# A change to a kernel

A Trainium2 kernel in Tile. Each change is traced through the code before it is run; then its result is given, and at the end why.

## The inputs

From the reference program:

~~~python
kernel_name = 'mk_metaformer_d2_conv_nchw128_0a6681'
~~~

The reference program's inputs, by name, type and shape:

~~~text
x: float32 [2, 128, 64, 64]
L0_conv_b1_offw: float32 [2, 128, 1, 1]
L0_conv_b1_offb: float32 [2]
L0_conv_b1_modw: float32 [1, 128, 1, 1]
L0_conv_b1_modb: float32 [1]
L0_conv_b1_regw: float32 [256, 128, 1, 1]
L0_conv_b1_gng: float32 [256]
L0_conv_b1_gnb: float32 [256]
L0_conv_b2_offw: float32 [2, 128, 1, 1]
L0_conv_b2_offb: float32 [2]
L0_conv_b2_modw: float32 [1, 128, 1, 1]
L0_conv_b2_modb: float32 [1]
L0_conv_b2_regw: float32 [256, 128, 1, 1]
L0_conv_b2_gng: float32 [256]
L0_conv_b2_gnb: float32 [256]
L0_conv_b3_offw: float32 [18, 128, 3, 3]
L0_conv_b3_offb: float32 [18]
L0_conv_b3_modw: float32 [9, 128, 3, 3]
L0_conv_b3_modb: float32 [9]
L0_conv_b3_regw: float32 [256, 128, 3, 3]
L0_conv_b3_gng: float32 [256]
L0_conv_b3_gnb: float32 [256]
L0_conv_b4_offw: float32 [98, 128, 7, 7]
L0_conv_b4_offb: float32 [98]
L0_conv_b4_modw: float32 [49, 128, 7, 7]
L0_conv_b4_modb: float32 [49]
L0_conv_b4_regw: float32 [256, 128, 7, 7]
L0_conv_b4_gng: float32 [256]
L0_conv_b4_gnb: float32 [256]
L0_conv_pool_w: float32 [256, 128, 1, 1]
L0_conv_pool_gng: float32 [256]
L0_conv_pool_gnb: float32 [256]
L0_conv_fuse_w: float32 [128, 1280, 1, 1]
L0_conv_fuse_gng: float32 [128]
L0_conv_fuse_gnb: float32 [128]
L0_ffn_router_w: float32 [128, 8]
L0_ffn_router_b: float32 [8]
L0_ffn_expert_w: float32 [8, 128, 128]
L0_ffn_expert_b: float32 [8, 128]
L1_conv_in_proj_w: float32 [512, 128]
L1_conv_dwconv_w: float32 [512, 1, 5, 5]
L1_conv_conv1d_w: float32 [256, 1, 4]
L1_conv_conv1d_b: float32 [256]
L1_conv_x_proj_w: float32 [40, 256]
L1_conv_dt_proj_w: float32 [256, 8]
L1_conv_dt_proj_b: float32 [256]
L1_conv_A_log: float32 [256, 16]
L1_conv_D: float32 [256]
L1_conv_out_proj_w: float32 [128, 256]
L1_conv_ca_fc1_w: float32 [16, 256]
L1_conv_ca_fc2_w: float32 [256, 16]
L1_conv_sa_conv_w: float32 [1, 2, 7]
L1_ffn_gate_w: float32 [64, 128]
L1_ffn_gate_b: float32 [64]
L1_ffn_weight1: float32 [64, 129, 512]
L1_ffn_weight2: float32 [64, 513, 128]
~~~

## The kernel

This version passes the check below. Parts that the changes do not touch are left out, as marked.

~~~python
import functools
from collections import deque
from contextlib import ExitStack
from itertools import chain
import concourse.bass as bass
import concourse.tile as tile
from concourse import mybir
from concourse._compat import with_exitstack
F32 = mybir.dt.float32
I32 = mybir.dt.int32
AF = mybir.ActivationFunctionType
ALU = mybir.AluOpType
AX = mybir.AxisListType
PSUM = bass.MemoryType.PSUM
ET = mybir.EngineType
DRAM = bass.MemoryType.DRAM
P = 128
B = 2
C = 128
H = W = 64
N = H * W
NT = N // P
GT = 4
OT = 2
# ... lines 25 to 27 left out
NG = NT // GT
BRANCH = [(1, 0), (1, 0), (3, 1), (7, 3)]
TAPS = [(j, ky, kx, p) for j, (k, p) in enumerate(BRANCH) for ky in range(k) for kx in range(k)]
NTAP = len(TAPS)
FIRST = [0, 1, 2, 11]
NO = 3 * NTAP
TW = H + 3
E0 = 8
E1 = 64
HID = 512
DS = 16
LC = 512
# ... lines 40 to 55 left out
class Env:
    def __init__(self, tc, ctx, d):
        self.tc, self.nc, self.d = tc, tc.nc, d
        cp = ctx.enter_context(tc.tile_pool(name="const", bufs=1))
        nc = self.nc
        self.ident = cp.tile([P, P], F32, name="ident")
        nc.sync.dma_start(out=self.ident, in_=d["c_ident"])
        self.gm16 = cp.tile([P, P], F32, name="gm16")
        nc.scalar.dma_start(out=self.gm16, in_=d["c_gm16"])
        self.gm8 = cp.tile([P, P], F32, name="gm8")
        nc.scalar.dma_start(out=self.gm8, in_=d["c_gm8"])
        self.zero = cp.tile([P, 512], F32, name="zero")
        nc.vector.memset(self.zero, 0.0)
# ... lines 69 to 74 left out
def token_norm_gen(env, pool, tag, src, dst, eps):
    nc = env.nc
    st = pool.tile([P, GT, 6], F32, name=tag + "_st", tag=tag + "_st")
    mv = pool.tile([P, GT, 2], F32, name=tag + "_mv", tag=tag + "_mv")
    rs = pool.tile([P, GT], F32, name=tag + "_rs", tag=tag + "_rs")
    for j in range(GT):
        nc.vector.bn_stats(st[:, j, :], src[:, j, :])
        nc.vector.bn_aggr(mv[:, j, :], st[:, j, :])
    yield from rstd_gen(nc, rs, mv[:, :, 1], eps)
    for j in range(GT):
        nc.vector.tensor_scalar(
            dst[:, j, :], src[:, j, :], mv[:, j, 0:1], rs[:, j : j + 1], ALU.subtract, ALU.mult
        )
    yield
def token_norm(*args):
    for _ in token_norm_gen(*args):
        pass
def transpose4(nc, ident, ps, srcs):
    for j, s in enumerate(srcs):
        nc.tensor.transpose(ps[:, j, :], s, ident)
def group_coefs_gen(env, pool, pp, mv, gamma, beta, gm, k, eps, tag):
    nc = env.nc
    new = lambda t: pool.tile([P, k], F32, name=f"{tag}_{t}", tag=f"{tag}_{t}")
    m, v, mg, d, sc, sh = (new(t) for t in ("m", "v", "mg", "d", "sc", "sh"))
# ... lines 99 to 101 left out
    for _ in range(4):
# ... lines 103 to 105 left out
    nc.vector.tensor_tensor(d, d, d, ALU.mult)
    nc.vector.tensor_tensor(d, d, mv[:, :, 1], ALU.add)
    nc.tensor.matmul(ps[:, 1, :], gm, d, start=True, stop=True)
    for _ in range(4):
# ... lines 110 to 113 left out
    nc.vector.tensor_tensor(sc, v, gamma, ALU.mult)
    nc.vector.tensor_tensor(d, mg, sc, ALU.mult)
    nc.vector.tensor_tensor(sh, beta, d, ALU.subtract)
    return sc, sh
class Side:
    def __init__(self):
        self.todo = deque()
    def add(self, *gens):
        self.todo.extend(gens)
    def step(self):
        while self.todo:
            try:
                return next(self.todo[0]) or SMALL
            except StopIteration:
                self.todo.popleft()
        return 0.0
    def drain(self):
        while self.todo:
            self.step()
def mixed(gens, n):
    todo, live = deque(gens), deque()
    while todo or live:
        if todo and len(live) < n:
            live.append(todo.popleft())
        gen = live.popleft()
        try:
            weight = next(gen)
            live.append(gen)
# ... lines 142 to 154 stand in the diff
        self.gn = wp.tile([P, 2, 10], F32, name="gn")
        self.gnf = wp.tile([P, 2], F32, name="gnf")
        self.stats = [wp.tile([P, 8, NG, 6], F32, name=f"stats{b}") for b in range(B)]
        self.xm = [wp.tile([P, 1], F32, name=f"xm{b}") for b in range(B)]
        self.table = [self.dp.tile([TW * TW, 4 * C], F32, name=f"table{b}", tag=f"table{b}") for b in range(B)]
        self.yd = [self.dp.tile([8, P, N], F32, name=f"yd{b}", tag=f"yd{b}") for b in range(B)]
        self.xp = [self.dp.tile([P, H + 6, W + 6], F32, name=f"xp{b}", tag=f"xp{b}") for b in range(B)]
        self.fd = [self.dp.tile([P, N], F32, name=f"fd{b}", tag=f"fd{b}") for b in range(B)]
        dram = lambda name, shape, dt: self.dp.tile(shape, dt, name=name, tag=name)
        self.w4d = {(1, g): dram(f"w4d{g}", [P, GT, NTAP, 4], F32) for g in range(NG)}
        self.idxd = {(1, g): dram(f"idxd{g}", [P, GT, NTAP], I32) for g in range(NG)}
        self.normed = set()
    def open_offsets(self, pool):
        wp = pool("l0a", 1)
        self.wa = wp.tile([P, 5, 10, 147], F32, name="wa")
        self.wb = wp.tile([P, 5, 5, 147], F32, name="wb")
        self.wc = wp.tile([P, 5, 5, NO], F32, name="wc")
        self.obias = wp.tile([P, NO], F32, name="obias")
        self.base = wp.tile([P, 4, NTAP], F32, name="base")
        self.xd = wp.tile([P, 3, XR, XC], F32, name="xd")
        self.yd0 = wp.tile([P, 3, 7, XC], F32, name="yd0")
        self.yd1 = wp.tile([P, 3, 6, XC], F32, name="yd1")
        self.padc = [wp.tile([P, 8, W + 6], F32, name=f"padc{i}") for i in range(2)]
        self.xsum = wp.tile([P, NG], F32, name="xsum")
        self.sp = pool("l0n", 1)
        self.op = pool("l0o", 1)
    def load_weights(self):
# ... lines 182 to 190 left out
        for r, at in ((0, 0), (2, 26)):
# ... lines 192 to 196 left out
        base, row = d["c_base"], OT * 2 * NTAP
        for il in range(4):
            own = self.base[il * 32 : (il + 1) * 32]
            at = base.offset + (il % 2) * 2 * NTAP
            load(own[:, 0:2, :], bass.AP(base.tensor, at, [[0, 32], [W * row, 2], [1, NTAP]]))
            at = base.offset + NTAP
            load(own[:, 2:4, :], bass.AP(base.tensor, at, [[2 * row, 32], [row, 2], [1, NTAP]]))
# ... lines 204 to 226 left out
        self.env.nc.sync.dma_start(out=self.regw[c], in_=self.env.d["regw"][:, c * CH : (c + 1) * CH, :])
    def zero_table(self, b):
        nc, z = self.env.nc, self.env.zero
        flat = self.table[b].rearrange("r e -> (r e)")
        n = TW * 4 * C // P
        for y in (0, TW - 2):
            to = flat[y * P * n : (y + 2) * P * n].rearrange("(t p n) -> p t n", t=2, p=P)
            nc.sync.dma_start(out=to, in_=z[:, :n].unsqueeze(1).to_broadcast([P, 2, n]))
        yield
        to = bass.AP(flat.tensor, flat.offset + (2 * TW - 2) * 4 * C, [[TW * 4 * C, H], [4 * C, 4], [1, 4 * C]])
        nc.sync.dma_start(out=to, in_=z[:H, :].unsqueeze(1).to_broadcast([H, 4, 4 * C]))
        yield
        for y in (0, 3 + H):
            nc.sync.dma_start(
                out=self.xp[b][:, y : y + 3, :], in_=z[:, : 3 * (W + 6)].rearrange("p (y x) -> p y x", y=3)
            )
    def norm(self, b, pp, tag):
        yield from self.zero_table(b)
        yield from mixed([self.norm_group(b, g, self.sp, pp, tag, slack=2) for g in range(NG)], 2)
        yield from self.norm_end(b)
    def norm_group(self, b, g, sp, pp, tag, xc=None, xn=None, slack=0):
        env, nc = self.env, self.env.nc
        tab = self.table[b].rearrange("(y x) e -> y x e", x=TW)
        xp = self.xp[b]
        if xc is None:
            xc = sp.tile([P, 512], F32, name=f"xc{g % 2}")
# ... lines 253 to 255 left out
        pt = pp.tile([P, GT, P], F32, name="nrm_pt", tag=tag)
        transpose4(nc, env.ident, pt, [xc[:, j * P : (j + 1) * P] for j in range(GT)])
        if xn is None:
            xn = sp.tile([P, GT, C], F32, name=f"xn{g % 2}")
        nc.scalar.copy(xn, pt)
        for _ in range(2 + slack):
            yield
        yield from token_norm_gen(env, sp, f"n0{g % 2}" if slack else "n0", xn, xn, 1e-6)
        pb = pp.tile([P, GT, P], F32, name="pad_pt", tag=tag)
        transpose4(nc, env.ident, pb, [xn[:, j, :] for j in range(GT)])
        at = self.padc[g % 2][:, :, 3 : 3 + W]
# ... lines 267 to 277 left out
        for _ in range(2 + slack):
# ... lines 279 to 281 left out
    def norm_end(self, b):
        nc = self.env.nc
        xm = self.xm[b]
# ... lines 285 to 288 left out
    def offset_stream(self, runs, ahead=None):
        nc = self.env.nc
        arith = iter(())
        todo = deque()
        def piece():
            nonlocal arith
            if todo:
                wait, fs = todo[0]
                if wait:
                    todo[0] = wait - 1, fs
# ... lines 299 to 307 left out
        for b, g, dst in runs:
# ... lines 309 to 322 left out
            run = {}
# ... lines 324 to 326 left out
            for fill in FILLS:
                self.p_f.rotate(-1)
                po = self.p_f[0].tile([P, 2, NO], F32, name="po")
# ... lines 330 to 345 left out
        for _ in arith:
# ... lines 347 to 350 left out
        self.env.nc.sync.dma_start(out=stage, in_=self.xp[b][:, y0 : y0 + XR, :])
# ... lines 352 to 378 left out
    def products(self, po, name, wins):
# ... lines 380 to 392 left out
        taps.sort(key=lambda t: -rank(*t[2:]))
        todo = []
# ... lines 395 to 408 left out
    def combine(self, fill, po, run, g, idx, w4, store):
        nc = self.env.nc
        two = lambda ap: ap.unsqueeze(1).to_broadcast([P, 2, NO])
        add = lambda out, x, y: nc.vector.tensor_tensor(out, x, y, ALU.add)
# ... lines 413 to 416 left out
        def new(other):
            run["raw"] = self.op.tile([P, OT, NO], F32, name="raw")
            add(run["raw"], run["to"], two(other))
        def first():
            run["to"] = self.op.tile([P, OT, NO], F32, name="to")
# ... lines 422 to 436 left out
    def corners(self, y0, py, raw, idx, w4, store):
        nc, sp = self.env.nc, self.op
        yxm = sp.tile([P, 3, OT, NTAP], F32, name="yxm")
        for i, (k, _) in enumerate(BRANCH):
# ... lines 441 to 475 left out
        row = sp.tile([P, n], F32, name="row")
# ... lines 477 to 500 left out
    def run(self, build, after):
        env, tc, nc = self.env, self.env.tc, self.env.nc
        pools = lambda ctx: lambda name, bufs, **kw: ctx.enter_context(tc.tile_pool(name=name, bufs=bufs, **kw))
        with ExitStack() as ctx:
# ... lines 505 to 510 left out
            first = ctx.enter_context(ExitStack())
# ... lines 512 to 518 left out
            with (
                tc.tile_pool(name="nrm", bufs=3) as sp,
                tc.tile_pool(name="nrmp", bufs=4, space=PSUM) as pp,
            ):
# ... lines 523 to 528 left out
                xn = self.vp.tile([P, GT, 4 * C], F32, name="v")
# ... lines 530 to 557 left out
            def more():
# ... lines 559 to 561 left out
            conv, rest = Side(), Side()
# ... lines 563 to 575 left out
            conv.drain()
# ... lines 577 to 579 left out
            side = ctx.enter_context(tc.tile_pool(name="l0ps", bufs=2, space=PSUM))
            rest.add(after(0, side))
            cur = self.load_group(1, 0)
            for g in range(NG):
                nxt = self.load_group(1, g + 1) if g + 1 < NG else None
                self.sample(1, g, *cur, conv, rest, 2, lambda: nxt)
# ... lines 586 to 600 left out
    def sample(self, b, g, idx, w4, conv, rest, pace, after):
        env, nc = self.env, self.env.nc
# ... lines 603 to 616 left out
        if not self.held:
            self.held.append(fetch(idx, 0))
        for br, (k, _) in enumerate(BRANCH):
            for t in range(FIRST[br], FIRST[br] + k * k):
# ... lines 621 to 624 left out
                if t + 1 < NTAP:
                    self.held.append(fetch(idx, t + 1))
                elif after():
                    self.held.append(fetch(after()[0], 0))
                v = self.held.popleft()
                v4 = v.rearrange("p j (q c) -> p j q c", q=4)
                w = pw[:, :, tw, :].unsqueeze(3).to_broadcast([P, GT, 4, C])
                nc.vector.tensor_tensor(v4, v4, w, ALU.mult)
# ... lines 633 to 635 left out
                pt = self.p_t.tile([P, GT, P], F32, name="pst")
                transpose4(nc, env.ident, pt, [v4[:, j, 0, :] for j in range(GT)])
                st = self.stp.tile([P, 512], F32, name="st", bufs=3)
                nc.scalar.copy(st, pt.rearrange("p j t -> p (j t)"))
                self.late.append(functools.partial(self.product, b, g, br, t, st))
                if len(self.late) > 2:
                    self.late.popleft()()
# ... lines 643 to 646 left out
                conv.step()
                for _ in range(pace):
                    rest.step()
    def product(self, b, g, br, t, st):
        nc = self.env.nc
        self.made[b] += 1
        first, last = t == FIRST[br], t == FIRST[br] + BRANCH[br][0] ** 2 - 1
        if first:
            self.out = [self.p_o.tile([P, 512], F32, name="out") for _ in range(2)]
        for half in range(2):
            nc.tensor.matmul(
# ... lines 658 to 660 left out
                start=first,
                stop=last,
            )
        c = t // CH
        if t % CH == CH - 1 and not (b == B - 1 and g == NG - 1 and c + 3 >= NCH):
            self.pending.append((4, functools.partial(self.load_chunk, (c + 3) % NCH)))
        if last:
            for half in range(2):
                r = 2 * br + half
                ys = self.stp.tile([P, 512], F32, name="ys", bufs=4)
# ... lines 671 to 679 stand in the diff
        nc.sync.dma_start(out=fw, in_=d["fuse_w"])
        nc.sync.dma_start(out=pw, in_=d["pool_w"])
        mv = fp.tile([P, 10, 2], F32, name="mv")
        while self.made[b] < NG * NTAP or self.pending:
            yield
        for i in range(8):
            nc.vector.bn_aggr(mv[:, i, :], stats[:, i, :, :])
            if i % 4 == 3:
# ... lines 688 to 690 left out
        for half in range(2):
            nc.tensor.matmul(px[:, half : half + 1], pw[:, half * P : (half + 1) * P], xm, start=True, stop=True)
        nc.vector.tensor_copy(mv[:, 8:10, 0], px)
        yield
        coefs = group_coefs_gen(env, fp, pp, mv, self.gn[:, 0, :], self.gn[:, 1, :], env.gm16, 10, 1e-5, "ga")
        sc, sh = yield from coefs
        x5 = fp.tile([P, 2], F32, name="x5")
        nc.vector.tensor_tensor(x5, mv[:, 8:10, 0], sc[:, 8:10], ALU.mult)
        nc.vector.tensor_tensor(x5, x5, sh[:, 8:10], ALU.add)
# ... lines 700 to 704 left out
        fv = fp.tile([P, 1], F32, name="fv")
        nc.vector.tensor_copy(fv, pf)
        yield
        nk = N // cs
        fst = fp.tile([P, nk, 6], F32, name="fst")
        def fetch(g):
            if g < nk:
                ycs[g] = sp.tile([P, 8, cs], F32, name="yc", bufs=2)
                cut = slice(g * cs, (g + 1) * cs)
                nc.sync.dma_start(out=ycs[g], in_=self.yd[b][:, :, cut].rearrange("r p t -> p r t"))
        ycs = {}
        fetch(0)
        for _ in range(3):
            yield
        held = deque()
        for g in range(nk):
            cut = slice(g * cs, (g + 1) * cs)
            yc = ycs.pop(g)
            fetch(g + 1)
            po = ps([P, cs], "pfo")
            for i in range(10):
                if i >= 2:
                    nc.tensor.matmul(po, fw[:, i - 2, :], yc[:, i - 2, :], start=i == 2, stop=i == 9)
                if i < 8:
                    nc.scalar.activation(
# ... lines 730 to 736 stand in the diff
            nc.scalar.activation(fa[:, :cs], po, AF.Identity, bias=fv)
            nc.scalar.dma_start(out=self.fd[b][:, cut], in_=fa[:, :cs])
            held.append(functools.partial(nc.vector.bn_stats, fst[:, g, :], fa[:, :cs]))
        for _ in range(2):
            for _ in range(4):
                yield
            held.popleft()()
        fmv = fp.tile([P, 1, 2], F32, name="fmv")
# ... lines 745 to 771 stand in the diff
        self.eb = wp.tile([E0, C], F32, name="eb")
        self.tri = wp.tile([P, E0, E0], F32, name="tri")
        nc.sync.dma_start(out=self.rw, in_=d["router_w"])
        nc.sync.dma_start(out=self.rb, in_=d["router_b"].partition_broadcast(P))
# ... lines 776 to 810 stand in the diff
        nc.scalar.activation(lg, lg, AF.Exp)
        yield
        yield
        nc.vector.tensor_reduce(s1, lg, AX.X, ALU.add)
        nc.vector.reciprocal(s1, s1)
        nc.vector.tensor_tensor(lg, lg, s1.unsqueeze(2).to_broadcast([P, GT, E0]), ALU.mult)
        mine = lg.unsqueeze(3).to_broadcast(big)
        other = lg.unsqueeze(2).to_broadcast(big)
# ... lines 819 to 823 left out
        nc.vector.tensor_tensor(eq, eq, self.tri.unsqueeze(1).to_broadcast(big), ALU.mult)
        nc.vector.tensor_tensor(gt, gt, eq, ALU.add)
        rank = sp.tile([P, GT, E0], F32, name="rank")
        nc.vector.tensor_reduce(rank, gt, AX.X, ALU.add)
        yield
        gate = sp.tile([P, GT, E0], F32, name="gate")
        nc.vector.scalar_tensor_tensor(gate, rank, 1.5, lg, ALU.is_lt, ALU.mult)
        nc.vector.tensor_reduce(s1, gate, AX.X, ALU.add)
# ... lines 832 to 872 stand in the diff
NPATCH = NI * NJ
NPOS = PH * PW
CG = 64
SMALL = 0.11
TB = 1
AHEAD = 3
BCB = 5
def view(ap, offset, dims):
    return bass.AP(ap.tensor, ap.offset + offset, [list(ap.ap[0])] + [list(x) for x in dims])
def position_matrices(env, pos):
    nc, w = env.nc, env.d["dwconv_w"]
    n = KP * NPOS * CG
    flat = pos.rearrange("o p s c -> o p (s c)")
    for o in range(512 // CG):
        for at in range(0, NPOS * CG, 512):
            nc.sync.dma_start(out=flat[o, :, at : at + 512], in_=env.zero[:KP, :512])
            if at % 1024:
                yield
    for t in range(25):
        dy, dx = divmod(t, 5)
        for o in range(512 // CG):
            to = bass.AP(
                pos.tensor,
                pos.offset + o * n + (dy * (PW + 4) + dx) * NPOS * CG,
                [[((PW + 4) * NPOS + PW) * CG, PH], [(NPOS + 1) * CG, PW], [1, CG]],
            )
            src = w[t : t + 1, o * CG : (o + 1) * CG].unsqueeze(1).to_broadcast([1, PW, CG])
            nc.sync.dma_start(out=to, in_=src.to_broadcast([PH, PW, CG]))
            yield
class L1Conv:
    def __init__(self, env, dp, wp, x2, x3):
# ... lines 904 to 910 stand in the diff
            t = wp.tile(shape, F32, name="w_" + name)
            nc.sync.dma_start(out=t, in_=d[name] if src is None else src)
            return t
        self.c1w = load("conv1d_w", [P, 2, 4])
        self.c1b = load("conv1d_b", [P, 2])
        self.xpw = load("x_proj_w", [P, 2, 40])
        self.dtb = load("dt_proj_b", [P, 2])
        self.A = load("A_log", [P, 2, DS])
# ... lines 919 to 923 left out
        self.sqb = wp.tile([P, len(SQUARES)], F32, name="sqb")
        for i, (_, t, _) in enumerate(SQUARES):
            nc.vector.memset(self.sqb[:, i : i + 1], t)
        nc.scalar.activation(self.A, self.A, AF.Exp)
        nc.vector.tensor_scalar(self.A, self.A, -1.0, None, ALU.mult)
        self.xsd = [self.dp.tile([256, 3 + N], F32, name=f"xsd{b}", tag=f"xsd{b}") for b in range(B)]
        self.zsd = [self.dp.tile([256, N], F32, name=f"zsd{b}", tag=f"zsd{b}") for b in range(B)]
        self.att = [self.dp.tile([2, N + 6], F32, name=f"att{b}", tag=f"att{b}") for b in range(B)]
        self.sad = [self.dp.tile([1, N], F32, name=f"sad{b}", tag=f"sad{b}") for b in range(B)]
        self.w1 = [wp.tile([P, 2, 4], F32, name=f"w1_{b}") for b in range(B)]
        for b in range(B):
            for h in range(2):
                nc.sync.dma_start(out=self.xsd[b][h * P : (h + 1) * P, 0:3], in_=self.env.zero[:, 0:3])
            for s in range(2):
# ... lines 938 to 943 stand in the diff
        held = deque()
        def later(*todo):
            held.append(todo)
            if len(held) > 2:
                for f in held.popleft():
                    f()
        def last():
            while held:
                for f in held.popleft():
                    f()
                yield 0.3
            yield
# ... lines 956 to 968 stand in the diff
            ch = o * CG % yg
            if ch == 0:
                Y = sp.tile([NPATCH, NPOS, yg], F32, name="Y", bufs=1)
            tm = sp.tile([KP, NPOS, CG], F32, name="tm", bufs=TB)
            nc.sync.dma_start(out=tm, in_=self.pos[o])
            X = sp.tile([KP, CG, NPATCH], F32, name="X", bufs=1)
            own = ipw[:, o * CG : (o + 1) * CG]
            for p0 in range(0, NPATCH, 8):
                ps = bank([KP, 8, CG], "ps1")
                for k in range(8):
                    i, j = divmod(p0 + k, NJ)
                    patch = hs[:, j, PH * i : PH * i + PH + 4, :].rearrange("p y x -> p (y x)")
                    nc.tensor.matmul(ps[:, k, :], patch, own, start=True, stop=True)
                later(copy(X[:, :, p0 : p0 + 8], ps.rearrange("p k c -> p c k")))
                yield 0.65
            yield from last()
            for c0 in range(0, CG, 8):
                ps = bank([NPATCH, 8, NPOS], "ps2")
# ... lines 987 to 990 left out
                later(copy(Y[:, :, ch + c0 : ch + c0 + 8], ps.rearrange("p c s -> p s c")))
                yield 0.45
            yield from last()
# ... lines 994 to 996 left out
            for py in range(PH):
                img = sp.tile([yg, NI, W], F32, name="img", tag="io", bufs=3)
                at = (o + 1) * CG % 256 or 256
                ch = slice(at - yg, at)
                dst = self.xsd[b][ch, 3:] if x_half else self.zsd[b][ch, :]
                dst = dst.rearrange("c (i y x) -> c y i x", y=PH, x=W)[:, py, :, :]
                for x0, nx in ((0, 4), (4, 2)):
                    ps = bank([yg, nx, NPATCH], "ps3")
                    for x in range(nx):
                        nc.tensor.transpose(ps[:, x, :], Y[:, py * PW + x0 + x, :], env.ident[:NPATCH, :NPATCH])
                    nj = NJ if x0 + nx <= W - PW * (NJ - 1) else NJ - 1
                    to = view(img, x0, [(W, NI), (PW, nj), (1, nx)])
                    todo = [copy(to, ps.rearrange("p x (i j) -> p i j x", j=NJ)[:, :, 0:nj, :])]
                    if x0:
                        todo.append(functools.partial(nc.sync.dma_start, out=dst, in_=img))
                    later(*todo)
                    if x0 or b == B - 1:
                        yield 0.45
            yield from last()
            if not x_half:
                nc.vector.tensor_reduce(zst[:, 0, (o - 4) * CG // yg, :], Y, AX.X, ALU.add)
                yield
# ... lines 1019 to 1034 stand in the diff
        nc.scalar.copy(
            hs[:, 1:NJ, rows, 0:PW].rearrange("p j y x -> p y j x"),
# ... lines 1037 to 1042 stand in the diff
        nc = self.env.nc
        xs = sp.tile([P, 512], F32, name="xst", tag="io", bufs=3)
        nc.sync.dma_start(out=xs, in_=self.xsd[b][half * P : (half + 1) * P, 3 + g * 512 : 3 + (g + 1) * 512])
        for _ in range(3):
            yield
        nc.vector.tensor_reduce(st[:, half, 0, g : g + 1], xs, AX.X, ALU.add)
        nc.vector.tensor_reduce(st[:, half, 1, g : g + 1], xs, AX.X, ALU.max)
        yield
    def channel_attention(self, b, sp, bank):
        nc = self.env.nc
        st = sp.tile([P, 2, 2, NG], F32, name="st8", bufs=1)
        yield from mixed([self.channel_stats(b, h, g, st, sp) for h in range(2) for g in range(NG)], 2)
        one = lambda shape, name: sp.tile(shape, F32, name=name, bufs=1)
        amp = one([P, 2, 2], "amp")
        for half in range(2):
            nc.vector.tensor_reduce(amp[:, half, 0:1], st[:, half, 0, :], AX.X, ALU.add)
            nc.vector.tensor_reduce(amp[:, half, 1:2], st[:, half, 1, :], AX.X, ALU.max)
            nc.vector.tensor_scalar(amp[:, half, 0:1], amp[:, half, 0:1], 1.0 / N, None, ALU.mult)
        yield
        p1 = bank([16, 2], "p1")
# ... lines 1063 to 1066 left out
        nc.vector.tensor_tensor(r2, r1, p1, ALU.mult)
        yield
        p2 = bank([P, 2, 2], "p2")
# ... lines 1070 to 1074 left out
        nc.vector.tensor_tensor(self.w1[b], self.c1w, ca.unsqueeze(2).to_broadcast([P, 2, 4]), ALU.mult)
        yield
    def position_attention(self, b, zst, sp, bank):
# ... lines 1078 to 1081 left out
        nc.vector.tensor_scalar(zz[:, 0, :], zz[:, 0, :], 1.0 / 256, None, ALU.mult)
        yield
        att = self.att[b]
        last = W - PW * (NJ - 1)
        for s in range(2):
            img = att[s, 3 : 3 + N].rearrange("(i y x) -> i y x", y=PH, x=W)
            for i in range(NI):
                src = zz[NJ * i : NJ * (i + 1), s, :].rearrange("p (y x) -> p y x", x=PW)
                nc.sync.dma_start(
                    out=img[i, :, 0 : W - last].rearrange("y (j x) -> j y x", x=PW), in_=src[0 : NJ - 1, :, :]
                )
                nc.sync.dma_start(out=img[i, :, W - last :].unsqueeze(0), in_=src[NJ - 1 : NJ, :, 0:last])
                if i % 2:
                    yield
        for _ in range(6):
            yield 0.25
        yield from mixed([self.position_weights(b, g, sp, bank) for g in range(NG)], 3)
    def position_weights(self, b, g, sp, bank):
        nc, att = self.env.nc, self.att[b]
        sh = sp.tile([14, 512], F32, name="sh14", tag="io", bufs=3)
        for s in range(2):
            nc.sync.dma_start(
                out=sh[7 * s : 7 * s + 7, :],
                in_=bass.AP(att.tensor, att.offset + s * (N + 6) + g * 512, [[1, 7], [1, 512]]),
# ... lines 1106 to 1108 left out
        pa = bank([1, 512], "pa")
        nc.tensor.matmul(pa, self.saw, sh, start=True, stop=True)
        row = sp.tile([1, 512], F32, name="row", tag="io", bufs=3)
        nc.scalar.activation(row, pa, AF.Sigmoid)
        nc.sync.dma_start(out=self.sad[b][:, g * 512 : (g + 1) * 512], in_=row)
        yield
    def prepare(self, b, k, sp, pp, res):
        env, nc = self.env, self.env.nc
        l0 = k * LC
        bank = lambda shape, name: pp.tile(shape, F32, name=name, tag="m")
        wk = lambda name: sp.tile([P, 2, LC], F32, name=name, tag="wk", bufs=5)
        xc = sp.tile([P, 2, LC + 3], F32, name="xc", bufs=1)
        nc.sync.dma_start(
            out=xc, in_=self.xsd[b].rearrange("(h p) l -> p h l", p=P)[:, :, l0 : l0 + LC + 3]
# ... lines 1123 to 1135 left out
        for h in halves:
            bias = self.c1b[:, h : h + 1]
# ... lines 1138 to 1183 left out
        nc.scalar.activation(e, e, AF.Exp, scale=-1.0)
# ... lines 1185 to 1189 left out
        for i, (sc, _, add) in enumerate(SQUARES):
# ... lines 1191 to 1206 left out
    def scan(self, sp, ps, pp, rest, ahead):
        env, nc = self.env, self.env.nc
# ... lines 1209 to 1214 left out
        NK = N // LC
# ... lines 1216 to 1218 left out
        gen, res = nxt(0)
        for _ in gen:
            pass
        units = [(k, n, half) for k in range(B * NK) for n in range(DS) for half in range(2)]
# ... lines 1223 to 1241 left out
        adds, py = deque(), {}
        def add(k, half, by, what, first, last):
            if first:
                py[k, half] = ps.tile([P, LC], F32, name=f"py{half}", tag=f"py{half}", bufs=1)
# ... lines 1246 to 1253 left out
        side, keep, credit = Side(), None, 0
        for u, (k, n, half) in enumerate(units):
# ... lines 1256 to 1258 left out
            last = n == DS - 2 and half == 0
# ... lines 1260 to 1277 left out
            sc = sp.tile([P, LC], F32, name="sc", bufs=6)
            nc.vector.tensor_tensor(sc, s, bc[:, 1, :], ALU.mult)
            keep = state[:, half, n : n + 1], s[:, LC - 1 : LC]
# ... lines 1281 to 1292 left out
        for _ in project(B * NK - 1):
            pass
    def project(self, b, k, py, ys, sp, pp):
        nc = self.env.nc
        xr = sp.tile([P, GT, C], F32, name="xr", bufs=1)
# ... lines 1298 to 1303 left out
        po = pp.tile([P, GT, P], F32, name="po", tag="m")
# ... lines 1305 to 1319 left out
    def run(self, after, ahead):
        tc = self.env.tc
        with (
            tc.tile_pool(name="scs", bufs=2) as sp,
            tc.tile_pool(name="scp", bufs=2, space=PSUM) as ps,
            tc.tile_pool(name="scm", bufs=3, space=PSUM) as pp,
# ... lines 1326 to 1335 left out
NHC = HID // P
EARLY = 9
LATE = 4
class L1Ffn:
    def __init__(self, env, ctx):
        self.env, self.ctx = env, ctx
        self.early, self.w1 = None, []
# ... lines 1343 to 1346 left out
        self.env.nc.sync.dma_start(out=w1, in_=src)
# ... lines 1348 to 1353 left out
    def run(self, x3, out):
        tc, nc, d = self.env.tc, self.env.nc, self.env.d
        env = self.env
        with ExitStack() as ctx:
            wp = ctx.enter_context(tc.tile_pool(name="f1w", bufs=1))
# ... lines 1359 to 1364 left out
            pq = ctx.enter_context(tc.tile_pool(name="f1q", bufs=1, space=PSUM))
            pd = pq.tile([P, P], F32, name="pd")
            self.gate(x3, G, s1, pd, late)
            hp = ctx.enter_context(tc.tile_pool(name="f1h", bufs=1))
# ... lines 1369 to 1378 left out
            with (
                tc.tile_pool(name="f1o", bufs=3) as sp,
                tc.tile_pool(name="f1op", bufs=4, space=PSUM) as pp,
            ):
                for i, (b, g) in enumerate(work):
# ... lines 1384 to 1386 left out
                    flat = px.rearrange("p j t -> p (j t)")
# ... lines 1388 to 1395 left out
    def gate(self, x3, G, s1, pd, late):
        env, tc, nc, d = self.env, self.env.tc, self.env.nc, self.env.d
        with (
            tc.tile_pool(name="f1r", bufs=1) as rp,
            tc.tile_pool(name="f1s", bufs=2) as sp,
            tc.tile_pool(name="f1p", bufs=2, space=PSUM) as pp,
        ):
            xn = rp.tile([P, NT, B, C], F32, name="xn")
            for g in range(NG):
                for b in range(B):
                    cut = slice(g * GT, (g + 1) * GT)
# ... lines 1407 to 1413 left out
            gb = rp.tile([P, 1], F32, name="gb")
# ... lines 1415 to 1420 left out
            for g in range(NG):
                pl = pp.tile([P, 512], F32, name="pl")
                for b in range(B):
                    dst = xn[:, g * GT : (g + 1) * GT, b, :]
                    token_norm(env, sp, "n3", dst, dst, 1e-5)
                    pb = pp.tile([P, GT, P], F32, name="pb")
                    transpose4(nc, env.ident, pb, [dst[:, j, :] for j in range(GT)])
                    xnt = sp.tile([P, 512], F32, name="xnt")
# ... lines 1429 to 1445 left out
            for g in range(NG):
                cut = slice(g * 512, (g + 1) * 512)
                nc.vector.tensor_tensor(G[:, cut], lg[:, cut], G[:, cut], ALU.subtract)
                nc.scalar.mul(G[:, cut], G[:, cut], total)
                pt = pp.tile([P, GT, P], F32, name="pgt", tag="pb")
# ... lines 1451 to 1463 left out
            for b in range(B):
                own = slice(b * E1, (b + 1) * E1)
                nc.vector.tensor_copy(rows[own, :], pw[own, b, :])
            nc.tensor.transpose(pd, rows, env.ident)
    def experts(self, hp, pd, ob, w2b, late, then):
        env, tc, nc, d = self.env, self.env.tc, self.env.nc, self.env.d
        K = E1 // EQ
        R = P // EQ
        own = hp.tile([P, E1, P], F32, name="own")
        for q in range(K):
            (nc.vector if q % 2 else nc.gpsimd).memset(own[:, q * EQ : (q + 1) * EQ, :], 0.0)
        w1b = hp.tile([P, K, HID], F32, name="w1b")
        for q in range(K):
            nc.scalar.dma_start(
                out=w1b[:, q, :],
                in_=d["weight1"][q * EQ : (q + 1) * EQ, C, :].unsqueeze(1).to_broadcast([EQ, R, HID]),
            )
        pick = hp.tile([P, K, NHC, P], F32, name="pick")
        nc.gpsimd.memset(pick, 0.0)
        for q in range(K):
            for c in range(NHC):
                to = view(pick, (q * NHC + c) * P + q * EQ, [(E1, B), (1, EQ)])
                nc.gpsimd.tensor_copy(to, view(env.ident, c * B, [(1, B), (R, EQ)]))
        for q in range(K):
            for b in range(B):
                to = view(own, q * EQ * P + b, [(P + R, EQ)])
                nc.vector.tensor_copy(to, pd[:, b * E1 + q * EQ : b * E1 + (q + 1) * EQ])
        with (
            tc.tile_pool(name="f1b", bufs=2) as bp,
            tc.tile_pool(name="f1hp", bufs=2, space=PSUM) as pp,
            tc.tile_pool(name="f1op1", bufs=1, space=PSUM) as po,
        ):
# ... lines 1496 to 1503 left out
            for q in range(K):
# ... lines 1505 to 1510 left out
                hs = bp.tile([P, HID], F32, name="hs")
                nc.vector.tensor_tensor(hs, ph, w1b[:, q, :], ALU.add)
                nc.scalar.activation(hs, hs, AF.Gelu)
                pt = pp.tile([P, NHC, P], F32, name="pt")
                for c in range(NHC):
                    nc.tensor.transpose(pt[:, c, :], view(hs, c, [(NHC, P)]), env.ident)
                to = view(own, q * EQ * P, [(P + R, EQ), (B, NHC), (1, B)])
                nc.vector.tensor_copy(to, view(pt, 0, [(R, EQ), (P, NHC), (1, B)]))
# ... lines 1519 to 1521 left out
            pa = po.tile([P, P], F32, name="pa")
            for q in range(K):
# ... lines 1524 to 1534 left out
                nc.scalar.copy(os, ph)
                for c in range(NHC):
                    nc.tensor.matmul(
                        pa, pick[:, q, c, :], os[:, c, :], start=q == 0 and c == 0, stop=q == K - 1 and c == NHC - 1
                    )
            for b in range(B):
                nc.vector.memset(ob[b], 0.0)
                mine = slice(b * E1, (b + 1) * E1)
                nc.vector.tensor_tensor(ob[b][mine, :], pa[mine, :], w2b[mine, :], ALU.add)
@with_exitstack
def metaformer_kernel(ctx: ExitStack, tc: tile.TileContext, d: dict, out: bass.AP):
# ... lines 1546 to 1552 stand in the diff
    with tc.manual_schedule(engines={ET.PE, ET.DVE, ET.Activation, ET.Pool, ET.SP}), ExitStack() as l0:
# ... lines 1554 to 1567 stand in the diff
def _layout(i):
    import numpy as np
    a = {k: np.asarray(v) for k, v in i.items()}
    d = {"x": a["x"].reshape(B, C, N)}
    wmat, bias = [], []
    for j, (k, _) in enumerate(BRANCH):
        ow, ob = a[f"L0_conv_b{j + 1}_offw"], a[f"L0_conv_b{j + 1}_offb"]
        w = np.concatenate([ow[0::2], ow[1::2], a[f"L0_conv_b{j + 1}_modw"]], 0)
        wmat.append(w.transpose(1, 2, 3, 0))
        bias += [ob[0::2], ob[1::2], a[f"L0_conv_b{j + 1}_modb"]]
# ... lines 1578 to 1581 left out
    d["obias"] = np.concatenate(bias)
# ... lines 1583 to 1595 left out
    d["expert_w"] = a["L0_ffn_expert_w"].transpose(1, 0, 2).reshape(C, E0 * C)
    d["expert_b"] = a["L0_ffn_expert_b"].reshape(1, E0 * C)
# ... lines 1598 to 1618 left out
        same = part[:, None] // n == part[None, :] // n
        d[f"c_gm{n}"] = same.astype(np.float32) / n
    base = np.empty((P, OT, 2, NTAP), np.float32)
    for t, (_, ky, kx, pad) in enumerate(TAPS):
        base[:, :, 0, t] = 2 * np.arange(OT)[None, :] + (part // W)[:, None] + ky - pad
        base[:, :, 1, t] = (part % W)[:, None] + kx - pad
    d["c_base"] = base.reshape(P, OT, 2 * NTAP)
    d["c_tri"] = np.tril(np.ones((E0, E0), np.float32), -1)
    return {k: np.ascontiguousarray(v) for k, v in d.items()}
def kernel(**inputs):
# ... lines 1629 to 1638 left out
    out = nc.dram_tensor("out_dram", (B, C, N), F32, kind="ExternalOutput").ap()
# ... lines 1640 to 1642 left out
    return r.results[0]["out_dram"].reshape(B, C, H, W)
~~~

## The check

Each version is built for the chip and then run in the instruction-level simulator with its race detector on. The run must end, and the outputs must be finite and agree with the reference within bounds. A version can fail by a data race, a semaphore race, a deadlock, NaN or inf, wrong values, a read of memory that it has not written, or a refusal by the build. The simulator fills memory that was never written with NaN and refuses most reads of bytes that still belong to an earlier tile. Tile gives a tile its slot at its first write; tiles of one tag take their slots in the order in which the code first writes them, while other ready work may be reordered; a deadlock over slots is found when the kernel is built.

## Change 1, to the kernel above

~~~diff
--- before.py
+++ after.py
@@ -142,13 +142,27 @@
             yield weight
         except StopIteration:
             pass
+def paced(gens, every, most, units):
+    todo, live, last, since = deque(gens), deque(), None, every
+    while todo or live:
+        if todo and (since >= every or not live) and len(live) < most:
+            last, since = todo.popleft(), 0
+            live.append(last)
+        n, gen = len(live), live.popleft()
+        since += gen is last
+        try:
+            next(gen)
+            live.append(gen)
+            yield units / n
+        except StopIteration:
+            pass
 def together(gens, n):
     for _ in mixed(gens, n):
         pass
 class L0Conv:
-    def __init__(self, env, ctx, x1):
+    def __init__(self, env, ctx):
         tc, nc, d = env.tc, env.nc, env.d
-        self.env, self.x1 = env, x1
+        self.env = env
         pool = lambda name, bufs, **kw: ctx.enter_context(tc.tile_pool(name=name, bufs=bufs, **kw))
         wp = pool("l0w", 1)
         self.dp = pool("l0d", 1, space=DRAM)
@@ -671,9 +685,9 @@
                 nc.scalar.copy(ys, self.out[half])
                 nc.scalar.dma_start(out=self.yd[b][r, :, g * 512 : (g + 1) * 512], in_=ys)
                 self.pending.append((4, functools.partial(nc.vector.bn_stats, self.stats[b][:, r, g, :], ys)))
-    def finish(self, b, fp, sp, pp, cs):
+    def finish(self, b, cp, fp, sp, pp, cs):
         env, nc, d = self.env, self.env.nc, self.env.d
-        x1, stats, xm = self.x1[b], self.stats[b], self.xm[b]
+        stats, xm = self.stats[b], self.xm[b]
         ps = lambda shape, name: pp.tile(shape, F32, name=name, tag="m")
         fw = fp.tile([P, 10, C], F32, name="fw")
         pw = fp.tile([P, 256], F32, name="pwl")
@@ -730,7 +744,7 @@
                         yc[:, i, :], yc[:, i, :], AF.Relu, bias=sh[:, i : i + 1], scale=sc[:, i : i + 1]
                     )
                 if i % 2:
-                    yield 0.38
+                    yield 0.75
                 if i == 7 and len(held) > 1:
                     held.popleft()()
             fa = sp.tile([P, 512], F32, name="fa", bufs=3)
@@ -745,27 +759,28 @@
         nc.vector.bn_aggr(fmv[:, 0, :], fst)
         coefs = group_coefs_gen(env, fp, pp, fmv, self.gnf[:, 0:1], self.gnf[:, 1:2], env.gm8, 1, 1e-5, "gf")
         sc, sh = yield from coefs
-        def residual(g):
-            cut = slice(g * 512, (g + 1) * 512)
-            xc = sp.tile([P, 512], F32, name="xr", bufs=2)
-            nc.sync.dma_start(out=xc, in_=d["x"][b, :, cut])
-            fa = sp.tile([P, 512], F32, name="fa", bufs=3)
-            nc.sync.dma_start(out=fa, in_=self.fd[b][:, cut])
-            for _ in range(3):
-                yield
-            nc.scalar.activation(fa, fa, AF.Relu, bias=sh, scale=sc)
-            yield
-            yield
-            for py in range(2):
-                nat = view(xc, py * W, [(2 * W, 4), (2, 32), (1, 2)])
-                nc.vector.tensor_tensor(nat, view(fa, py * 256, [(32, 4), (1, 32), (P, 2)]), nat, ALU.add)
-            nc.sync.dma_start(out=x1[:, cut], in_=xc)
-            yield
-        yield from mixed([residual(g) for g in range(NG)], 2)
+        keep = cp.tile([P, 2], F32, name="keep")
+        nc.vector.tensor_copy(keep[:, 0:1], sc)
+        nc.vector.tensor_copy(keep[:, 1:2], sh)
+        return keep
+    def residual(self, b, g, keep, xc, sp):
+        nc, cut = self.env.nc, slice(g * 512, (g + 1) * 512)
+        nc.sync.dma_start(out=xc, in_=self.env.d["x"][b, :, cut])
+        fa = sp.tile([P, 512], F32, name="fa", tag="t", bufs=4)
+        nc.sync.dma_start(out=fa, in_=self.fd[b][:, cut])
+        for _ in range(3):
+            yield
+        nc.scalar.activation(fa, fa, AF.Relu, bias=keep[:, 1:2], scale=keep[:, 0:1])
+        yield
+        yield
+        for py in range(2):
+            nat = view(xc, py * W, [(2 * W, 4), (2, 32), (1, 2)])
+            nc.vector.tensor_tensor(nat, view(fa, py * 256, [(32, 4), (1, 32), (P, 2)]), nat, ALU.add)
+        yield
 class L0Ffn:
     def __init__(self, env, dp, wp, gp):
         nc, d = env.nc, env.d
-        self.env, self.dp, self.gp = env, dp, gp
+        self.env, self.dp, self.gp, self.used = env, dp, gp, 0
         self.rw = wp.tile([P, E0], F32, name="rw")
         self.rb = wp.tile([P, E0], F32, name="rb")
         self.ew = wp.tile([P, E0 * C], F32, name="ew")
@@ -776,35 +791,44 @@
         nc.sync.dma_start(out=self.ew, in_=d["expert_w"])
         nc.sync.dma_start(out=self.eb, in_=d["expert_b"].rearrange("o (e c) -> (o e) c", c=C))
         nc.sync.dma_start(out=self.tri, in_=d["c_tri"].partition_broadcast(P))
-    def group(self, b, g, x1, x2, sp, pp):
+    def take(self):
+        while self.used > 1:
+            yield
+        self.used += 1
+    def give(self):
+        self.used -= 1
+    def group(self, b, g, residual, norm, x2, sp, pp):
         env, nc = self.env, self.env.nc
         bank = lambda shape, name: pp.tile(shape, F32, name=name, tag="m")
-        more = 2 if b == B - 1 else 0
-        xt = sp.tile([P, GT, C], F32, name="xt")
-        xc = sp.tile([P, GT, P], F32, name="xc")
-        nc.sync.dma_start(out=xc.rearrange("p j t -> p (j t)"), in_=x1[:, g * 512 : (g + 1) * 512])
-        yield
-        yield
+        row = lambda name: sp.tile([P, GT, C], F32, name=name, tag="t", bufs=4)
+        xc = sp.tile([P, 512], F32, name="xc", bufs=4)
+        yield from residual(b, g, xc, sp)
+        yield from self.take()
         pt = bank([P, GT, P], "pt")
-        transpose4(nc, env.ident, pt, [xc[:, j, :] for j in range(GT)])
+        transpose4(nc, env.ident, pt, [xc[:, j * P : (j + 1) * P] for j in range(GT)])
+        yield
+        xt = row("xt")
         nc.scalar.copy(xt, pt)
-        for _ in range(2 + more):
-            yield
-        xn = sp.tile([P, GT, C], F32, name="xn")
-        yield from token_norm_gen(env, sp, "n1", xt, xn, 1e-5)
+        self.give()
+        yield
+        yield from token_norm_gen(env, sp, "n1", xt, xt, 1e-5)
+        yield from self.take()
         pb = bank([P, GT, P], "pb")
-        transpose4(nc, env.ident, pb, [xn[:, j, :] for j in range(GT)])
+        transpose4(nc, env.ident, pb, [xt[:, j, :] for j in range(GT)])
+        yield
         xnt = sp.tile([P, GT, P], F32, name="xnt")
         nc.scalar.copy(xnt, pb)
-        yield
+        self.give()
+        yield
+        yield from self.take()
         pl = bank([P, GT, E0], "pl")
         for j in range(GT):
             nc.tensor.matmul(pl[:, j, :], xnt[:, j, :], self.rw, start=True, stop=True)
-        for _ in range(2 + more):
-            yield
+        yield
         big = [P, GT, E0, E0]
         lg = sp.tile([P, GT, E0], F32, name="lg")
         nc.vector.tensor_tensor(lg, pl, self.rb.unsqueeze(1).to_broadcast([P, GT, E0]), ALU.add)
+        self.give()
         s1 = sp.tile([P, GT], F32, name="s1")
         nc.vector.tensor_reduce(s1, lg, AX.X, ALU.max)
         nc.vector.tensor_tensor(lg, lg, s1.unsqueeze(2).to_broadcast([P, GT, E0]), ALU.subtract)
@@ -832,41 +856,56 @@
         nc.vector.reciprocal(s1, s1)
         nc.vector.tensor_tensor(gate, gate, s1.unsqueeze(2).to_broadcast([P, GT, E0]), ALU.mult)
         yield
+        yield from self.take()
         pg = bank([E0, GT, P], "pg")
         for j in range(GT):
             nc.tensor.transpose(pg[:, j, :], gate[:, j, :], env.ident)
-        gtr = sp.tile([E0, GT, P], F32, name="gtr")
-        nc.scalar.copy(gtr, pg)
+        yield
+        gtr = sp.tile([E0, 512], F32, name="gtr")
+        nc.scalar.copy(gtr, pg.rearrange("e j t -> e (j t)"))
+        self.give()
         gd = self.dp.tile([E0, 512], F32, name=f"gd{b}_{g}", tag=f"gd{b}_{g}")
-        nc.scalar.dma_start(out=gd, in_=gtr.rearrange("e j t -> e (j t)"))
+        nc.scalar.dma_start(out=gd, in_=gtr)
+        for _ in range(2):
+            yield
         gb = sp.tile([P, E0, 512], F32, name="gb")
         nc.sync.dma_start(out=gb, in_=gd.partition_broadcast(P))
-        for _ in range(3 + 4 * more):
-            yield 0.2
-        flat = xnt.rearrange("p j t -> p (j t)").unsqueeze(1)
+        for _ in range(3):
+            yield
+        flat = xnt.rearrange("p j t -> p (j t)")
         h = E0 - self.gp
-        if self.gp:
-            nc.gpsimd.tensor_tensor(gb[:, h:, :], gb[:, h:, :], flat.to_broadcast([P, E0 - h, 512]), ALU.mult)
         for e in range(0, h, 2):
-            nc.vector.tensor_tensor(
-                gb[:, e : e + 2, :], gb[:, e : e + 2, :], flat.to_broadcast([P, 2, 512]), ALU.mult
-            )
-            yield
-        po = bank([P, GT, C], "po")
-        for j in range(GT):
-            cut = slice(j * P, (j + 1) * P)
-            for e in range(E0):
-                nc.tensor.matmul(
-                    po[:, j, :], gb[:, e, cut], self.ew[:, e * C : (e + 1) * C], start=e == 0, stop=False
-                )
-            nc.tensor.matmul(po[:, j, :], gtr[:, j, :], self.eb, start=False, stop=True)
-            if j % 2:
+            if self.gp:
+                for i in range(e, e + 2):
+                    nc.gpsimd.tensor_tensor(gb[:, h + i, :], gb[:, h + i, :], flat, ALU.mult)
+                    nc.vector.tensor_tensor(gb[:, i, :], gb[:, i, :], flat, ALU.mult)
+                    yield
+            else:
+                two = flat.unsqueeze(1).to_broadcast([P, 2, 512])
+                nc.vector.tensor_tensor(gb[:, e : e + 2, :], gb[:, e : e + 2, :], two, ALU.mult)
                 yield
-        for _ in range(1 + 2 * more):
-            yield
-        nc.vector.tensor_tensor(xt, xt, po, ALU.add)
-        nc.sync.dma_start(out=x2[:, g * GT : (g + 1) * GT, :], in_=xt)
-        yield
+        yield from self.take()
+        po = bank([P, 512], "po")
+        for e in range(E0):
+            nc.tensor.matmul(po, self.ew[:, e * C : (e + 1) * C], gb[:, e, :], start=e == 0, stop=False)
+            if e == E0 // 2:
+                yield
+        nc.tensor.matmul(po, self.eb, gtr, start=False, stop=True)
+        yield
+        yield
+        nc.vector.tensor_tensor(xc, xc, po, ALU.add)
+        self.give()
+        yield
+        yield from self.take()
+        pq = bank([P, GT, P], "pq")
+        transpose4(nc, env.ident, pq, [xc[:, j * P : (j + 1) * P] for j in range(GT)])
+        yield
+        xo = row("xo")
+        nc.scalar.copy(xo, pq)
+        self.give()
+        nc.sync.dma_start(out=x2[:, g * GT : (g + 1) * GT, :], in_=xo)
+        yield
+        yield from norm(b, xo, row("hn"), g, sp, bank, self)
 PH, PW = 8, 6
 KP = (PH + 4) * (PW + 4)
 NI, NJ = H // PH, (W + PW - 1) // PW
@@ -904,7 +943,7 @@
         nc, d = env.nc, env.d
         self.env, self.dp, self.x2, self.x3 = env, dp, x2, x3
         self.pos = dp.tile([512 // CG, KP, NPOS, CG], F32, name="pos")
-        self.wp = wp
+        self.wp, self.hs = wp, {}
     def constants(self):
         nc, d, wp = self.env.nc, self.env.d, self.wp
         def load(name, shape, src=None):
@@ -938,6 +977,13 @@
                 nc.sync.dma_start(out=self.att[b][s : s + 1, 0:3], in_=self.env.zero[0:1, 0:3])
                 nc.sync.dma_start(out=self.att[b][s : s + 1, N + 3 :], in_=self.env.zero[0:1, 0:3])
             yield
+    def borders(self, b, hp):
+        hs = self.hs[b] = hp.tile([P, NJ, H + 4, PW + 4], F32, name="hs")
+        for j in range(NJ):
+            self.env.nc.vector.memset(hs[:, j, :, :], 0.0)
+            if j % 4 == 3:
+                yield
+        yield
     def convs(self, b, sp, pp):
         env, nc, d = self.env, self.env.nc, self.env.d
         bank = lambda shape, name: pp.tile(shape, F32, name=name, tag="m")
@@ -956,13 +1002,8 @@
         copy = lambda out, in_: functools.partial(nc.scalar.copy, out, in_)
         ipw = sp.tile([P, 512], F32, name="ipw", bufs=1)
         nc.sync.dma_start(out=ipw, in_=d["in_proj_w"])
-        hs = sp.tile([P, NJ, H + 4, PW + 4], F32, name="hs", bufs=1)
-        for j in range(NJ):
-            nc.vector.memset(hs[:, j, :, :], 0.0)
-            if j % 4 == 3:
-                yield
-        yield
-        yield from mixed([self.norm(b, g, hs, sp, bank) for g in range(NG)], 2)
+        hs = self.hs[b]
+        yield
         yg = CG if b == 0 else 2 * CG
         zst = sp.tile([NPATCH, 2, 256 // yg, NPOS], F32, name="zst", bufs=1)
         for o in range(512 // CG):
@@ -1019,16 +1060,12 @@
                 nc.vector.tensor_reduce(zst[:, 1, (o - 4) * CG // yg, :], Y, AX.X, ALU.max)
             yield
         yield from mixed([self.position_attention(b, zst, sp, bank), self.channel_attention(b, sp, bank)], 2)
-    def norm(self, b, g, hs, sp, bank):
-        env, nc = self.env, self.env.nc
-        hn = sp.tile([P, GT, C], F32, name="hn", tag="io", bufs=3)
-        nc.sync.dma_start(out=hn, in_=self.x2[b][:, g * GT : (g + 1) * GT, :])
-        yield
-        yield
-        yield from token_norm_gen(env, sp, "n2", hn, hn, 1e-6)
+    def norm(self, b, x, hn, g, sp, bank, banks):
+        env, nc, hs = self.env, self.env.nc, self.hs[b]
+        yield from token_norm_gen(env, sp, "n2", x, hn, 1e-6)
+        yield from banks.take()
         pb = bank([P, GT, P], "pb")
         transpose4(nc, env.ident, pb, [hn[:, j, :] for j in range(GT)])
-        yield
         yield
         pb = pb.rearrange("p j (y x) -> p (j y) x", x=W)
         rows = slice(2 + 8 * g, 10 + 8 * g)
@@ -1037,6 +1074,7 @@
             pb[:, :, 4:W].rearrange("p y (j x) -> p y j x", x=PW),
         )
         nc.scalar.copy(hs[:, 0, rows, 2:PW], pb[:, :, 0:4])
+        banks.give()
         nc.scalar.copy(hs[:, 0 : NJ - 1, rows, PW : PW + 4], hs[:, 1:NJ, rows, 0:4])
         yield
     def channel_stats(self, b, half, g, st, sp):
@@ -1546,7 +1584,6 @@
     env = Env(tc, ctx, d)
     dp = ctx.enter_context(tc.tile_pool(name="x", bufs=1, space=DRAM))
     tile_d = lambda shape, name: [dp.tile(shape, F32, name=f"{name}{b}", tag=f"{name}{b}") for b in range(B)]
-    x1 = tile_d([P, N], "x1_")
     x2, x3 = tile_d([P, NT, C], "x2_"), tile_d([P, NT, C], "x3_")
     keep = ctx.enter_context(tc.tile_pool(name="keep", bufs=1))
     last = L1Ffn(env, ctx)
@@ -1554,14 +1591,18 @@
         mixer = L1Conv(env, dp, keep, x2, x3)
         def after(b, pp):
             first = b == 0
-            with tc.tile_pool(name=f"fin{b}", bufs=1) as sp:
-                yield from conv.finish(b, sp, sp, pp, 256)
-            with tc.tile_pool(name=f"f0w{b}", bufs=1) as wp, tc.tile_pool(name=f"f0s{b}", bufs=2) as sp:
-                ffn = L0Ffn(env, dp, wp, 0 if first else E0 // 2)
-                yield from mixed([ffn.group(b, g, x1[b], x2[b], sp, pp) for g in range(NG)], 2)
-            with tc.tile_pool(name=f"cv{b}", bufs=2) as sp:
-                yield from mixer.convs(b, sp, pp)
-        conv = L0Conv(env, l0, x1)
+            with tc.tile_pool(name=f"hp{b}", bufs=1) as hp:
+                with tc.tile_pool(name=f"fin{b}", bufs=1) as sp:
+                    keep = yield from conv.finish(b, hp, sp, sp, pp, 512)
+                yield from mixer.borders(b, hp)
+                residual = lambda b, g, xc, sp: conv.residual(b, g, keep, xc, sp)
+                with tc.tile_pool(name=f"f0w{b}", bufs=1) as wp, tc.tile_pool(name=f"f0s{b}", bufs=2) as sp:
+                    ffn = L0Ffn(env, dp, wp, 0 if first else E0 // 2)
+                    groups = [ffn.group(b, g, residual, mixer.norm, x2[b], sp, pp) for g in range(NG)]
+                    yield from paced(groups, 12, 4, 0.5)
+                with tc.tile_pool(name=f"cv{b}", bufs=2) as sp:
+                    yield from mixer.convs(b, sp, pp)
+        conv = L0Conv(env, l0)
         conv.run(chain(mixer.constants(), position_matrices(env, mixer.pos)), after)
         mixer.run(functools.partial(after, 1), last.ahead)
     last.run(x3, out)
~~~

### Trace

1. The hunks, in order.
 - `paced`: a new generator scheduler.
 - `L0Conv.__init__`: drops `x1`.
 - `finish`: takes `cp`; the yield weight becomes 0.75. The residual moves out, and a `keep` tile of [P, 2] is written and returned.
 - `residual`: a generator that fills a caller's `xc`; `fa` is in tag `t`, bufs 4.
 - `L0Ffn`: the counter `used` with `take`/`give`. `group` is rewritten: `xc` bufs 4, tag `t` for `fa`, `xt`, `xo`, `hn`, `po` now [P, 512] with channels on partitions, a new `pq`, then `norm`.
 - `L1Conv`: `hs` moves to pool `hp` through `borders`; `norm` takes SBUF input.
 - `after`: pools nest inside `hp{b}`, with cs 512 and `paced(groups, 12, 4, 0.5)`. DRAM `x1` goes.

2. `paced` by hand. `since` starts at 12, so group 0 enters and `since` is 0. Each `next` of the newest group adds one; after 12 of its steps the next enters if `len(live) < 4`. An empty `live` admits one at once. A StopIteration drops the generator, so the loop ends after 8 groups.

3. `finish` with cs = 512. `nk` is 8 and `fst` is [P, 8, 6]. `ps([P, cs])` is 512 fp32, 2 KiB, one bank, which the Trainium skill gives as the limit for one matmul output. `yc` has two slots: `ycs.pop(g)`, then `fetch(g + 1)`, so two are live.
 `held` at g = 0 ends with 1 entry and at g = 1 with 2. At g = 2 one pops at `i == 7` and one is appended, and so on to g = 7, which leaves 2. The two final `held.popleft()()` match. `fa` has at most three live for three slots. Each `bn_stats` covers 512 elements, as in `ys`. Closed.

4. Does `keep` outlive `fin`? `keep = cp.tile(...)` has `cp` = `hp`, and both columns are copied from `sc` and `sh`, each [P, 1] for k = 1. Inside `after` the name `keep` is local; the pool `keep` in the outer function was passed to `L1Conv` outside `after`. The lambda binds the local one, which is set before any group runs.

5. Residual. `xc` comes from `d["x"][b, :, cut]`, `fa` from `fd`, then Relu with `bias=keep[:, 1:2], scale=keep[:, 0:1]`, the same order as the old `bias=sh, scale=sc`. The two adds with `view(xc, py * W, ...)` are the old ones. The old code stored that tile to `x1[:, cut]` and reloaded the same slice, so dropping the round trip leaves the same [channel, 512 tokens] in `xc`.

6. The mathematics of `group`. `pt[:, j, :]` is tokens by channels. `xt` may be normalised in place because the skip value is now `xc`; `token_norm_gen` is elementwise per j after its statistics.
 The matmul has lhsT `ew[:, e*C:(e+1)*C]` (C_in by C_out) and rhs `gb[:, e, :]` (C_in by 512), giving C_out by tokens. The bias is `eb` (8 by C) as lhsT with `gtr` (8 by 512). By the skill's lhsT.T @ rhs, this is the transpose of the old result, and token order j*128 + t is common to `gtr`, `xnt`, `xc`. One accumulation group runs in the bank, start only at e = 0. `xc += po` has one PSUM input. `pq` transposes back to [tokens, GT, C], the layout of `x2`.

7. Expert halves. With gp = 4, h = 4: e = 0 gives i 0, 1 and e = 2 gives i 2, 3. DVE covers 0 to 3, Pool covers 4 to 7. All operands are SBUF, [P, 512]. With gp = 0, e = 0, 2, 4, 6 cover all eight. No expert is missed.

8. PSUM slots. `take` admits a holder only while `used` is at most 1, so two banks are held. Side pool `l0ps` has 2, `scm` has 3; the old `mixed(..., 2)` with one bank per group held at most two as well. Gives come after the last read: `pt` after the copy, `pl` after the `lg` add, `po` after the add, norm's `pb` after its two PSUM reads (the third copy reads only `hs`). Can all groups spin? Every group gives before its next `take`, so a holder always moves. Closed.

9. Tag `t`, four slots, up to four groups. Let r be the yields of `rstd_gen`, whose lines are left out; other yields left out could shift the counts too. Per group: `fa` steps 0 to 6, `xt` 8 to 10+r, `xo` about 32+r to 33+2r, `hn` 33+2r to 34+2r. `row("hn")` is called early, but the slot is taken at the normalising write.
 With groups 12 steps apart and r = 2: phases 0, 12, 24, 36 hold `fa`, `xt`, nothing, `xo`: 3. Phases 1, 13, 25, 37 hold `fa`, none, none, `xo` and `hn`: 3. With r = 6: phases 2, 14, 26, 38 hold 3; phases 9, 21, 33, 45 hold `xt`, none, none, `xo` and `hn`: 3. Five are never reached, and a short `take` delay leaves one spare slot.

10. Tags with two slots and four groups. `xnt` lives from 11+r to about 26+r, 15 steps, so the third group's copy comes 24 steps later, after release. `gtr` spans about 10, `gb` about 8, `lg` and `s1` a few. Could `take` waits eat the 9 spare steps? Each group holds banks for roughly 9 of some 40 steps, so two banks are rarely both taken, and the longest hold, `po`, is about 3 steps. `xc` has four slots for at most four live groups. No slot cycle follows.

11. `hs`. `borders` memsets all eleven j before the first group, and `norm` writes rows 2+8g to 10+8g, disjoint between groups. The wrap copy reads `hs[:, 1:NJ, rows, 0:4]`, written by the first copy of the same group. `convs` starts after `paced` ends and takes `self.hs[b]`, still alive since `hp` encloses `cv`. `x2` is still stored from `xo` for `project`.

12. DRAM and queues. `gd` goes out on the ACT queue and comes in on SP; Tile tracks the tile and adds the wait. Removing `x1` removes a write/read pair only. No printed use of `x1` remains.

13. Space. `hs` is 11*68*10*4 = 29,920 bytes. For b = 0 the FFN phase is about 63 KiB of `f0s`, 5 KiB of weights and `hs`, near 98 KB. The old peak, `convs` with `hs`, was near 87 KB. For b = 1 `convs` is about 12 KB larger because `yg` is 128, so that peak barely moves. The b = 0 growth is near 10 KB; the pools open beside it are partly left out, so the total cannot be formed.

14. Pacing. Finish: 16*5*0.38 = 30.4 before, 8*5*0.75 = 30 now. The groups: about 128 rounds at 0.5, 64. The lines that drain the side work in `scan` are left out.

15. Weighing. No printed line gives a race, a wrong index or a cycle. The riskiest new access is the shared tag `t` across four groups, closed by the 12-step stagger with at most three tiles live. What remains is SBUF space for b = 0, which the printed lines cannot settle. The forecast is that the version passes.

Verdict before the run: it passes the check (chance of passing: 75 in 100).

### Result

The version passed the check.

## Why change 1 passed

A near version deadlocked:

~~~text
DeadlockException: Deadlock detected!
Tile regw2_20594 (needed by I-20595, InstDMACopy from kernel.py::243) is waiting for a slot of tag 'regw2' (without tag= or offset=, a tile's tag is its name) of pool 'l0rw' (bufs=1); all of that tag's slots are held by regw2_20094.
Tile xnt_20340 (needed by I-20341, InstTensorCopy from kernel.py::822) is waiting for a slot of tag 'xnt' (without tag= or offset=, a tile's tag is its name) of pool 'f0s0' (bufs=2); all of that tag's slots are held by xnt_19899, xnt_19928.
[cut]
~~~

From that version to this one:

~~~diff
--- before.py
+++ after.py
@@ -144,19 +144,17 @@
             pass
 def paced(gens, every, most, units):
-    todo, live, since = deque(gens), deque(), every
+    todo, live, last, since = deque(gens), deque(), None, every
     while todo or live:
         if todo and (since >= every or not live) and len(live) < most:
-            live.append([todo.popleft(), 0])
-            since = 0
-        run = min(live, key=lambda r: r[1])
-        n = len(live)
+            last, since = todo.popleft(), 0
+            live.append(last)
+        n, gen = len(live), live.popleft()
+        since += gen is last
         try:
-            next(run[0])
-            run[1] += 1
-            if run is live[-1]:
-                since += 1
+            next(gen)
+            live.append(gen)
             yield units / n
         except StopIteration:
-            live.remove(run)
+            pass
 def together(gens, n):
     for _ in mixed(gens, n):
~~~

The place most likely to break was `xnt`: two slots in pool `f0s0`, with up to four groups live. One group holds its tile from `nc.scalar.copy(xnt, pb)` to the last expert multiply, 16 of its steps.

The kernel holds because `paced` is a true round robin: `live.popleft()`, `next(gen)`, `live.append(gen)`. Older groups get one step for each step of the newest, and `since += gen is last` admits the next group only after 12 such steps. So the third copy comes about 24 steps behind the first, beyond the 16.

The near version ran `min(live, key=lambda r: r[1])`. A new group starts at count 0, so it alone ran to 12 while the others stood still. Then the next was admitted, until all four stood at 12 and moved in lockstep. The third group thus reached its copy with the first two not past their multiplies. The message says this: `xnt_20340` waits, slots held by `xnt_19899` and `xnt_19928`. The stalled `regw2` tile is likely the conv stream caught in the same cycle; the cut message does not show the link.

The rule, from the check's statement of Tile, from Tile's release of a tile after all its accesses, and from the message: a tag's slots go out in code order, and a slot is freed only by its holder's last use. The builder found the cycle, so the near version was never simulated.

On a chip. No chip run of this version is shown, and a pass in the simulator leaves that open.

The trace in hindsight. The trace reached the outcome for the right cause: step 10 set the 15-step life of `xnt` against a copy 24 steps later, and step 2 gave the stagger. The recount gives 11+r to 27+r counted from 1, one step more.

Step 9, "`fa` steps 0 to 6": in the count its other figures use, `fa` is 1 to 6. Its "Five are never reached" was tried only at r = 2 and r = 6, with `rstd_gen` left out; the pass shows that no slot cycle arose, not that maximum. Step 10's `take` margin was an estimate. Step 13 could not form the space total; the build's acceptance settles it.

To carry over. When interleaved generators each write one tile of a tag with fewer slots than live generators, run the scheduler by hand: check that older holders advance while a newcomer catches up, and that the stagger exceeds each tile's life divided by its slots.
